# A change to a kernel

A Trainium2 kernel in raw Bass. Each change is traced through the code before it is run; then its result is given, and at the end why.

## The inputs

From the reference program:

~~~python
kernel_name = 'mk_gnn_preln_d2_gnn_r8_45eb65'
~~~

The reference program's inputs, by name, type and shape:

~~~text
x: float32 [12500, 64]
src: int32 [200000]
dst: int32 [200000]
edge_attr_64: float32 [200000, 64]
L0_gnn_W1l: float32 [64, 64]
L0_gnn_W1r: float32 [64, 64]
L0_gnn_b1: float32 [64]
L0_gnn_W2l: float32 [64, 64]
L0_gnn_W2r: float32 [64, 64]
L0_gnn_b2: float32 [64]
L1_gnn_W1: float32 [192, 64]
L1_gnn_b1: float32 [64]
L1_gnn_W2: float32 [64, 64]
L1_gnn_b2: float32 [64]
~~~

## The kernel

This version passes the check below. Parts that the changes do not touch are left out, as marked.

~~~python
from contextlib import ExitStack
import concourse.bass as bass
from concourse import mybir
P = 128
N = 12500
E = 200000
D = 64
D1 = D + 1
BT = 30
BE = BT * P
NB = -(-E // BE)
FULL = E // BE
REST = E - FULL * BE
W = P
W_SHIFT = 7
WINDOWS = N // W + 1
ROWS = WINDOWS * W
LAST = N - (WINDOWS - 1) * W
GW = 7
GROUPS = WINDOWS // GW
SW = 2 * W
SW_SHIFT = 8
SRC_WINDOWS = -(-N // SW)
GU = 7
NG = SRC_WINDOWS // GU
# ... lines 26 to 29 left out
FETCHED = 2
RB = 2
ET = 6
ES = BT // ET
SUB = ET * P
REST_P = REST // ET
REST_T = REST - REST_P * ET
LAG = 2
CH = 8
ZC = 1264
PT = 10
# ... lines 41 to 44 left out
PARTS = 3
# ... lines 46 to 54 left out
U32 = mybir.dt.uint32
# ... lines 56 to 58 left out
class Own:
    def __init__(self, nc, own, name):
        self.nc, self.own, self.name, self.all = nc, own, name, []
    def tmp(self, s, shape, dt=F32):
        return self.own.enter_context(self.nc.sbuf_tensor(f"{self.name}_{s}", shape, dt))
    def psum(self, s, shape, dt=F32):
        return self.own.enter_context(self.nc.psum_tensor(f"{self.name}_{s}", shape, dt))
    def sem(self, s):
        self.all.append(self.own.enter_context(self.nc.semaphore(f"{self.name}_{s}")))
        return self.all[-1]
    def clear(self):
        for sem in self.all:
            self.nc.gpsimd.sem_clear(sem)
    def sems(self, *names):
        return [self.sem(s) for s in names]
def several(n, make, s, *a):
    return [make(f"{s}{h}", *a) for h in range(n)]
def pair(make, s, *a):
    return several(2, make, s, *a)
def wait_alone(eng, sem, value):
    if not isinstance(value, int):
        value = eng.to_reg(value)
    eng.wait_ge(sem, 1)
    eng.wait_ge(sem, value)
def link(eng, ins, sem, value):
    ins.then_inc(sem, 1)
    eng.wait_ge(sem, value)
# ... lines 86 to 104 left out
def norm_vector(dve, k, s, part_ready, between=None):
    n = WINDOWS // s.parts
    for i in range(s.parts):
# ... lines 108 to 110 left out
        dve.scalar_tensor_tensor(k.centred[:, part, :], wide(s.sum[:, part], 2, [P, n, D]), -1.0 / D, k.x[:, part, :],
                                 ALU.mult, ALU.add).then_inc(s.centred, 1)
# ... lines 113 to 119 left out
    dve.tensor_scalar(s.var[:], s.var[:], 1.0 / D, EPS, ALU.mult, ALU.add).then_inc(s.var_ready, 1)
# ... lines 121 to 135 left out
class Norm:
    def __init__(self, k, o):
        self.parts = 7
        self.square = k.own
        self.sum, self.var, self.root, self.rough, self.fix = (o.tmp(t, [P, WINDOWS]) for t in ("sum", "var", "root", "rough", "fix"))
        self.step, self.centred, self.squared, self.var_ready, self.root_ready = o.sems("step", "centred", "squared", "var_ready", "root_ready")
def constants(nc, ctx, k):
    def sb(name, shape, dt=F32):
        return ctx.enter_context(nc.sbuf_tensor(name, shape, dt))
    def dram(name, shape, dt=F32):
        return nc.dram_tensor(name, shape, dt).ap()
    def sem(name):
        return ctx.enter_context(nc.semaphore(name))
    k.got_landed = several(NG, sem, "got_landed")
    k.missed_landed = {name: [sem(f"{name}_{what}_landed") for what in ("got", "other", "attr")] for name in ("missed1", "missed2", "missed3")}
# ... lines 151 to 153 left out
    k.iota = sb("iota", [P, SW])
    k.iota_b, k.nodes_b = sb("iota_b", [P, P], BF16), sb("nodes_b", [P, SW], BF16)
# ... lines 156 to 162 left out
    k.edge_attr_w = sb("edge_attr_w", [P, 2, D])
# ... lines 164 to 166 left out
    k.block_row = sb("block_row", [1, (1 + ES) * NB], I32)
    k.extra = sb("extra", [1, 1], I32)
    k.first_row = sb("first_row", [P, NG, FETCHED])
    k.place = sb("place", [P, NB, BT], U16)
    k.slot_src = sb("slot_src", [P, NB, SRC_WINDOWS], BF16)
    k.slot_dst = sb("slot_dst", [P, NB, SRC_WINDOWS], BF16)
    k.x = sb("x", [P, WINDOWS, D])
    k.rstd = sb("rstd", [P, WINDOWS])
    k.inv_count = sb("inv_count", [P, WINDOWS])
    k.acc = sb("acc", [P, WINDOWS + 2, D1])
# ... lines 177 to 183 stand in the diff
    k.sorted = dram("sorted_edges", [RB * RING_ROWS, D])
def setup(nc, k, io):
    with ExitStack() as own:
        o = Own(nc, own, "setup")
        norm_own = Own(nc, own, "norm0")
        norm = Norm(k, norm_own)
        spare = k.parts[0:NB].rearrange("q w i d -> q (w i d)").bitcast(F32)
        ids = [spare[:, 0:BE].bitcast(I32), k.acc[0:NB].rearrange("q w d -> q (w d)")[:, 0:BE].bitcast(I32)]
# ... lines 192 to 198 stand in the diff
        lowest, beyond = (o.tmp(s, [NB, ES], I32) for s in ("lowest", "beyond"))
        offset_i, reach_i = o.tmp("offset_i", [P, NB], I32), o.tmp("reach_i", [P, NB, ES], I32)
        reach = o.tmp("reach", [P, NB, ES])
        w_ps = o.psum("w_ps", [D, 8, D])
        ids_ps = pair(o.psum, "ids_ps", [P, AT, NB])
        tile_groups = [(t, min(t + AT, BT)) for t in range(0, BT, AT)]
        half = len(tile_groups)
        pieces = ((0,), (1, 2), (3, 4), (5, 6))
        x_landed = several(len(pieces), o.sem, "x_landed")
        ids_landed, ids_stored = ([o.sem(f"{s}_{what}") for s in ("src", "dst")] for what in ("landed", "stored"))
        cleared, ids_cleared, x_cleared, masks, w_landed, dst_float, src_float, relative, ids_turned, ids_kept = o.sems(
            "cleared", "ids_cleared", "x_cleared", "masks", "w_landed", "dst_float", "src_float", "relative", "ids_turned", "ids_kept")
        blocks_made, blocks_stored, offset_landed, row_landed, zeros_stored, w_turned, step, d_rows_made, d_rows_stored = o.sems(
# ... lines 212 to 216 left out
        def _(sp):
            most = NB // 16 * 16
            def load_ids(name, to, landed):
                for part in (slice(0, most), slice(most, FULL)):
                    sp.dma_start(to[part], io[name][part.start * BE:part.stop * BE].rearrange("(q e) -> q e", e=BE)).then_inc(landed, 16)
                sp.dma_start(to[FULL:NB, 0:REST], io[name][FULL * BE:E].rearrange("(q e) -> q e", q=1)).then_inc(landed, 16)
            def store(to, of, stored):
                for part in (slice(0, most), slice(most, FULL), slice(FULL, NB)):
                    sp.dma_start(to[part], of[part]).then_inc(stored, 16)
# ... lines 226 to 228 left out
            n = WINDOWS // norm.parts
# ... lines 230 to 239 left out
            for to, v in ((k.blocks[0], first), (k.blocks[1], offset), (k.pieces[0], lowest), (k.pieces[1], beyond)):
                sp.dma_start(to.rearrange("(q a) -> q a", q=NB), v[:]).then_inc(blocks_stored, 16)
            sp.wait_ge(blocks_stored, 16 * 4)
            sp.dma_start(offset_i[:], k.blocks[1:2, :].to_broadcast([P, NB])).then_inc(offset_landed, 16)
            sp.dma_start(reach_i[:].rearrange("p b j -> p (b j)"), k.pieces[1:2, :].to_broadcast([P, NB * ES])).then_inc(offset_landed, 16)
# ... lines 245 to 250 left out
            for stored in ids_stored:
                sp.wait_ge(stored, 16 * 3)
        @block.scalar
        def _(act):
            for i, name in enumerate(("L0_gnn_W1l", "L0_gnn_W1r", "L0_gnn_W2l", "L0_gnn_W2r")):
                act.dma_start(w_rows[:, i, :], io[name]).then_inc(w_landed, 16)
# ... lines 257 to 259 left out
            for to, name in ((k.conv_b[0], "L0_gnn_b1"), (k.conv_b[1], "L0_gnn_b2"), (k.edge_b1, "L1_gnn_b1")):
                act.dma_start(to[:], io[name].rearrange("(a d) -> a d", a=1).to_broadcast([P, D])).then_inc(w_landed, 16)
# ... lines 262 to 264 left out
            for i in range(2):
                act.dma_start(k.edge_attr_w[i * D:(i + 1) * D, i, :], w1[2 * D:3 * D, :]).then_inc(w_landed, 16)
            act.dma_start(windows_of_rows(k.b_table[ROWS:ROWS + SW, :]), zeros[:]).then_inc(zeros_stored, 16)
            def keep_ids(i):
                for g in range(i * half, (i + 1) * half):
                    t0, t1 = tile_groups[g % half]
                    to = (dst_f, src_i)[g // half]
# ... lines 272 to 300 left out
        def _(pe):
            pe.wait_ge(masks, 3)
            pe.wait_ge(w_landed, 16 * 13)
            for i in range(4):
                mm = pe.transpose(w_ps[:, i, :], w_rows[:, i, :], k.ident[0:D, 0:D])
            mm.then_inc(w_turned, 1)
            for g in range(2 * half):
# ... lines 308 to 314 left out
                for t in range(t0, t1):
                    mm = pe.transpose(ids_ps[g % 2][:, t - t0, :], ids_f[1 - g // half].rearrange("q (j p t) -> q j t p", j=ES, t=ET)[:, t // ET, t % ET, :],
                                      k.ident[0:NB, 0:NB])
                mm.then_inc(ids_turned, 1)
        @block.vector
        def _(dve):
            dve.memset(ids[1][32:NB, REST:], N).then_inc(ids_cleared, 1)
            dve.memset(ids[0][32:NB, REST:], NONE * SW).then_inc(ids_cleared, 1)
# ... lines 323 to 330 left out
            dve.sem_inc(cleared, 1)
# ... lines 332 to 334 left out
            link(dve, dve.tensor_reduce(lowest_f[:], dst.rearrange("q (j e) -> q j e", j=ES), AX, ALU.min), step, 2)
            link(dve, dve.tensor_reduce(least_f[:], lowest_f[:], AX, ALU.min), step, 3)
            dve.tensor_scalar(beyond_f[:], lowest_f[:], least_f[:, 0:1], None, ALU.subtract)
            dve.tensor_scalar(dst, dst, least_f[:, 0:1], 1.0, ALU.subtract, ALU.add).then_inc(relative, 1)
# ... lines 339 to 347 left out
            def keep_weights():
# ... lines 349 to 351 left out
                for to, mask in ((k.ident_b, k.ident), (k.before_b, ones)):
                    dve.tensor_copy(to[:], mask[:])
                dve.tensor_copy(k.iota_b[:], k.iota[:, 0:P])
                dve.tensor_scalar(k.nodes_b[:], k.iota[:], 1.0, None, ALU.add)
# ... lines 356 to 359 left out
            link(dve, dve.tensor_scalar(reach[:], reach_i[:], float(W), float(SW), ALU.add, ALU.min), step, 5)
            to = dst_f.rearrange("p b (j t) -> p (b j) t", j=ES)
            link(dve, dve.tensor_tensor(to, to, wide(reach[:].rearrange("p b j -> p (b j)"), 2, [P, NB * ES, ET]), ALU.is_gt), step, 6)
            dve.wait_ge(ids_kept, 2 * half)
            link(dve, dve.tensor_scalar(window_i[:], src_i[:], SW_SHIFT, None, ALU.arith_shift_right), step, 7)
            dve.scalar_tensor_tensor(k.src_window, dst_f, float(NONE), window_i[:], ALU.mult, ALU.add)
            link(dve, dve.tensor_scalar(src_i[:], src_i[:], SW - 1, None, ALU.bitwise_and), step, 8)
            dve.tensor_scalar(k.src_no, src_i[:], 1, None, ALU.add)
            dve.tensor_scalar(k.shift_to[:], offset_i[:], k.part_no[:, 0:1], None, ALU.add)
def project(nc, k, name, depth, weights, feed, relu, table, keep, steps=False, out=None, resident=False):
    with ExitStack() as own:
# ... lines 371 to 383 stand in the diff
            own.callback(o.clear)
# ... lines 385 to 391 stand in the diff
                    if n >= lag:
                        stage(g - lag, (h - lag) % 2, used + (h - lag) // 2, n if n == MANY else n - lag)
            in_rings(eng, GROUPS, 2, body, rounds=2)
            for late in range(1, 1 + max(lag for _, lag in stages)):
                for stage, lag in stages:
                    if lag >= late:
                        g = last + late - lag
                        stage(g, g % 2, g // 2, MANY)
        @block.vector
        def _(dve):
            def put(g, h, used, n):
                if n >= 2:
# ... lines 404 to 409 stand in the diff
                        dve.wait_ge(stored[h], 16 * used)
                    keep(dve, rows_ps[h][:, 0:GW, 0:cols], g, rows[h], step).then_inc(kept, 1)
                    return
                dve.wait_ge(first_ready, g + 1)
                dve.tensor_tensor(left[h][:], rows_ps[h][:, 0:GW, 0:D], rows_of(g, h)[:, :, 0, :], ALU.subtract)
                keep(dve, rows_ps[h][:, 0:GW, D:cols], g, None, step).then_inc(kept, 1)
            def third_part(g, h, used, n):
                dve.wait_ge(second_ready, g + 1)
                dve.tensor_tensor(rows_of(g, h)[:, :, 2, :], left[h][:], rows_of(g, h)[:, :, 1, :], ALU.subtract).then_inc(rows_ready, 1)
            if not split:
                staggered(dve, (put, 0), (take, 2))
            else:
                staggered(dve, (put, 0), (third_part, 3), (take, 2))
        @block.tensor
        def _(pe):
            def turn(g, h, used, n):
                wait_alone(pe, staged, g + 1)
                if n >= 2:
                    wait_alone(pe, h_t_ready, g - 1)
                for i in range(GW):
                    mm = pe.transpose(turn_ps[h][0:depth, i, :], stage[h][:, i, :], k.ident[:])
                mm.then_inc(turned, 1)
            def products(g, h, used, n):
# ... lines 433 to 438 stand in the diff
            staggered(pe, (turn, 1), (products, 2))
        @block.scalar
        def _(act):
            def turn_back(g, h, used, n):
                act.wait_ge(turned, g + 1)
# ... lines 444 to 458 stand in the diff
        if stored is None:
            return
        @block.sync
# ... lines 462 to 473 stand in the diff
                for h in range(2):
                    body(2 * i + h, h, i, MANY)
            for g in (last - 1, last):
                body(g, g % 2, g // 2, MANY)
            for h in range(2):
                sp.wait_ge(stored[h], 16 * (GROUPS // 2) + (16 if out is not None and h == last % 2 else 0))
class Sorting:
    def __init__(self, k, o):
        self.k = k
        self.member, self.planes = o.tmp("member", [P, BT, SRC_COLS], BF16), o.tmp("planes", [P, BT, 2, SRC_COLS], BF16)
        self.number = pair(o.tmp, "number", [P, 3, BT, QUAD], BF16)
        self.earlier, self.tile_rows = o.tmp("earlier", [BT, SRC_WINDOWS], BF16), o.tmp("tile_rows", [BT, BT, P], BF16)
# ... lines 486 to 490 left out
        self.row = o.tmp("slot_row", [SRC_WINDOWS, P], BF16)
        self.count_ps, self.rank_ps, self.slot_ps = o.psum("count_ps", [P, 512]), o.psum("rank_ps", [P, 512]), o.psum("slot_ps", [P, 512])
        self.row_ps = o.psum("row_ps", [P, 1024], BF16)
        self.numbered, self.member_made, self.planes_made, self.counted, self.earlier_kept, self.ranked, self.ranks_kept, self.chosen_made = o.sems(
            "numbered", "member_made", "planes_made", "counted", "earlier_kept", "ranked", "ranks_kept", "chosen_made")
        self.rank_taken, self.rank_kept, self.rank_spread, self.hot_made, self.scattered, self.slots_taken, self.row_turned, self.row_made = o.sems(
            "rank_taken", "rank_kept", "rank_spread", "slot_hot_made", "scattered", "slots_taken", "row_turned", "row_made")
        self.tables_made, self.row_stored, self.missed_summed, self.step = o.sems("tables_made", "row_stored", "missed_summed", "sort_step")
    def spread_numbers(self, act, c, h, n):
        if n >= 2:
            wait_alone(act, self.planes_made, c - 1)
        act.copy(self.number[h][:].rearrange("p i t q -> p (i t) q"),
                 wide(self.k.numbers[:, bass.ds(c, 1)].rearrange("p c i t -> p (c i t)"), 2, [P, 3 * BT, QUAD])).then_inc(self.numbered, 1)
# ... lines 504 to 518 left out
    def count(self, pe, c, n):
# ... lines 520 to 522 left out
        for t in range(BT):
            mm = pe.matmul(self.count_ps[0:BT, 0:SRC_WINDOWS], self.k.later_tile[:, BT - 1 - t:2 * BT - 1 - t], self.member[:, t, 0:SRC_WINDOWS],
                           start=(t == 0), stop=(t == BT - 1))
        mm.then_inc(self.counted, 1)
    def keep_earlier(self, act, c, n):
# ... lines 528 to 530 left out
        act.copy(self.earlier[:], self.count_ps[0:BT, 0:SRC_WINDOWS]).then_inc(self.earlier_kept, 1)
    def prefix(self, pe, c, n, j):
# ... lines 533 to 539 left out
        to = self.rank_ps[:, 0:PT * SRC_WINDOWS].rearrange("p (t w) -> p t w", w=SRC_WINDOWS)
        pe.matmul(to, self.k.before_b[:], self.member[:, j * PT:(j + 1) * PT, 0:SRC_WINDOWS], start=True, stop=False, skip_group_check=True)
        for t in tiles:
            mm = pe.matmul(to[:, t - j * PT, :], self.tile_rows[:, t, :], self.earlier[:], start=False, stop=(t == tiles[-1]), skip_group_check=True)
        mm.then_inc(self.ranked, 1)
    def keep_ranks(self, act, c, n, j):
# ... lines 546 to 548 left out
        act.copy(self.ranks[:, j * PT:(j + 1) * PT, :].rearrange("p t w -> p (t w)"), self.rank_ps[:, 0:PT * SRC_WINDOWS]).then_inc(self.ranks_kept, 1)
# ... lines 550 to 552 left out
    def sum_chosen(self, dve, c, n):
# ... lines 554 to 556 left out
        dve.tensor_reduce(self.rank[:], self.ranks[:], AX, ALU.add).then_inc(self.rank_taken, 1)
    def keep_rank(self, act, c):
        wait_alone(act, self.rank_taken, c + 1)
        act.copy(self.rank_of[:, bass.ds(c, 1), :].rearrange("p c t -> p (c t)"), self.rank[:]).then_inc(self.rank_kept, 1)
# ... lines 561 to 571 left out
    def scatter(self, pe, c, n, j):
# ... lines 573 to 577 left out
        to = self.slot_ps[:, 0:2 * SRC_WINDOWS].rearrange("p (i w) -> p i w", i=2)
        for t in range(j * PT, (j + 1) * PT):
            mm = pe.matmul(to, self.hot[:, t, :], self.planes[:, t, :, 0:SRC_WINDOWS], start=(t == 0), stop=(t == BT - 1))
        if j == PIECES - 1:
            mm.then_inc(self.scattered, 1)
# ... lines 583 to 626 left out
def conv(nc, k, name, sorting):
    with ExitStack() as own:
        o = Own(nc, own, name)
        cols = D1 if sorting else D
# ... lines 631 to 638 left out
        rows = several(bufs, o.tmp, "rows", [P, 2, PARTS * D + 2], BF16)
# ... lines 640 to 644 left out
        rows_ps, sums = several(banks, o.psum, "rows_ps", [P, 512]), pair(o.psum, "sums", [P, 512])
        got, index = [o.tmp(f"got{g}", [P, n, PARTS * D + 2], BF16) for g, n in enumerate(fetched)], pair(o.tmp, "index", [P, NG, FETCHED], U32)
# ... lines 647 to 682 left out
        def _(sp):
# ... lines 684 to 693 left out
            if not sorting:
                sp.wait_ge(zero_made, 1)
                to = k.sorted.rearrange("(p r) d -> p (r d)", p=P)
# ... lines 697 to 738 left out
        def _(pe):
            def expand(b, h, n, i):
# ... lines 741 to 745 left out
                for u in range(u0, u1):
                    at = (u - u0) * PARTS * D
                    for v in range(2):
                        mm = pe.matmul(rows_ps[(bs * h + i) % banks][:, at:at + PARTS * D], hot_t[(h + g) % 2][:, v, u * P:(u + 1) * P],
                                       k.parts[:, 2 * (GU * g + u) + v].rearrange("p i d -> p (i d)"), start=(v == 0), stop=(v == 1))
                mm.then_inc(expanded, 1)
            def reduce(b, h, n, i):
# ... lines 753 to 761 left out
                for u, row in here:
                    for v in range(2):
                        mm = pe.matmul(sums[h][:, v * wide_cols:(v + 1) * wide_cols], hot_d[(h + g) % 2][:, u, v * P:(v + 1) * P], row,
# ... lines 765 to 767 left out
            def move(b, n):
# ... lines 769 to 771 left out
                to = [moved_ps[:, v * cols:(v + 2) * cols] for v in range(2)]
# ... lines 773 to 819 left out
        def _(act):
# ... lines 821 to 825 left out
            def take_dst(b, h, n):
# ... lines 827 to 831 left out
                if not sorting:
# ... lines 833 to 836 left out
                    act.copy(index[h][:], row_of[:, bass.ds(b, 1)].rearrange("p b g f -> p (b g) f")).then_inc(index_made, 1)
# ... lines 838 to 868 left out
        def _(dve):
# ... lines 870 to 872 left out
            def make_hot(b, h, n, g):
# ... lines 874 to 885 left out
                same_number(dve, hot_d[hot], k.nodes_b[:] if sorting else nodes_ps[:, 0:SW // 2].bitcast(BF16), dst_of[h], g).then_inc(hot_d_made, 1)
            def take(b, h, n):
# ... lines 888 to 892 left out
                dve.tensor_reduce(block_sum[:, :, 0:D], both[:, :, 0:PARTS * D].rearrange("p v (i d) -> p v d i", i=PARTS), AX, ALU.add).then_inc(summed, 1)
            def add(b, n):
# ... lines 895 to 899 left out
                dve.tensor_tensor(part, part, moved_ps[:, 0:3 * cols].rearrange("p (v d) -> p v d", v=3), ALU.add).then_inc(added, 1)
# ... lines 901 to 912 left out
            def second(b, h, n):
                m = n if n == MANY else n + 2
                for g in range(3, NG):
# ... lines 916 to 919 left out
                    if g == 4 and n >= 1:
                        add(b - 1, n if n == MANY else n - 1)
# ... lines 922 to 934 left out
            if not sorting:
                link(dve, dve.tensor_copy(nodes_ps[:, 0:SW // 2], k.nodes_b[:].bitcast(F32)), nodes_kept, 1)
                units = k.slot_src[:].rearrange("p b (g u) -> p b g u", u=GU)[:, :, :, GU - FETCHED:GU]
                dve.tensor_tensor(row_of[:], units, wide(k.first_row[:], 1, [P, NB, NG, FETCHED]), ALU.add).then_inc(rows_numbered, 1)
                make_hot(0, 0, 0, 0)
            in_turn(dve, first, second)
            take(NB - 1, (NB - 1) % 2, MANY)
            add(NB - 1, MANY)
            if sorting:
                s.count_missed(dve)
def sum_edges(nc, k, edge_attr):
    with ExitStack() as own:
# ... lines 947 to 954 stand in the diff
        totals = pair(o.tmp, "totals", [P, GU, D1])
        src_of = pair(o.tmp, "src_of", [P, SRC_WINDOWS, QUAD], BF16)
        attr_ps, rows_ps, nodes_ps = o.psum("attr_ps", [P, 4, P]), pair(o.psum, "rows_ps", [P, CH, D]), o.psum("nodes_ps", [P, 512])
        a_ps, sums = pair(o.psum, "a_ps", [P, CH, D]), pair(o.psum, "sums", [P, 512])
        attr_landed, dst_landed, b_landed, scattered = (several(ES, o.sem, s) for s in ("attr_landed", "dst_landed", "b_landed", "scattered"))
        edges_landed, row_landed = several(NG, o.sem, "edges_landed"), several(NG, o.sem, "row_landed")
        turned, attr_ready, hot_b_made, product, rows_ready, index_made = o.sems("turned", "attr_ready", "hot_b_made", "product", "rows_ready", "index_made")
        split, a_first, a_second, src_ready, rest_landed, nodes_kept = o.sems("split", "a_first", "a_second", "src_ready", "rest_landed", "nodes_kept")
        hot_t_made, expanded, totaled, totals_kept, hot_made, summed, added = o.sems(
# ... lines 964 to 966 left out
        def in_turn(eng, slot, step=None, blocks=2):
            def first(b, h, n):
                if step is not None:
# ... lines 970 to 995 left out
        def one_on(b, h, j):
            to = (b, h, j + 1) if j + 1 < ES else (b + 1, 1 - h, 0)
            return to if placed(to[0], to[2]) else None
        @block.sync
        def _(sp):
            last = edge_attr[FULL * BE:FULL * BE + REST_P * ET, :].rearrange("(p t) d -> p (t d)", t=ET)
            rest = edge_attr[FULL * BE + REST_P * ET:E, :].rearrange("(p t) d -> p (t d)", p=1)
            most = REST_P // 16 * 16
            def load(b, h, n, j):
                if n >= 1:
                    sp.wait_ge(turned, ES * (b - 1) + j + 1)
                if isinstance(b, int) and b == NB - 1:
                    sp.dma_start(attr[j][REST_P:REST_P + 1, 0:REST_T * D], rest).then_inc(rest_landed, 16)
                    sp.dma_start(attr[j][most:REST_P, :], last[most:REST_P, :]).then_inc(rest_landed, 16)
                    sp.wait_ge(rest_landed, 32)
                    sp.dma_start(attr[j][0:most, :], last[0:most, :]).then_inc(attr_landed[j], 16)
                else:
                    sp.dma_start(attr[j][:], edge_attr[0:FULL * BE, :].rearrange("(p t) d -> p (t d)", t=ET)[bass.ds((ES * b + j) * P, P), :]).then_inc(attr_landed[j], 16)
                if n >= 1:
                    sp.wait_ge(product, ES * (b - 1) + j + 1)
                least = sp.value_load(k.block_row[0:1, bass.ds(ES * b + (NB + j), 1)], min_val=0, max_val=N)
                sp.dma_start(b_win[j][:], k.b_table[bass.ds(least, P), :]).then_inc(b_landed[j], 16)
                if n >= 1:
                    sp.wait_ge(hot_b_made, ES * (b - 1) + j + 1)
                sp.dma_start(dst_row[j][:], k.dst_rows[bass.ds(b, 1), j * ET * P:(j + 1) * ET * P].to_broadcast([P, ET * P])).then_inc(dst_landed[j], 16)
            def take(b, h, n, j):
                at = b - LAG
                if j == 0:
                    for s in range(ES):
                        sp.wait_ge(scattered[s], 16 * ET * (at + (1 if placed(at, s) else 0)))
                sp.wait_ge(hot_t_made, NG * at + j + 1)
                sp.dma_start(slot_row[j][:], k.slot_rows[bass.ds(at, 1), j * GU * P:(j + 1) * GU * P].to_broadcast([P, GU * P])).then_inc(row_landed[j], 16)
                sp.wait_ge(totaled, NG * at + j + 1)
                sp.dma_start(edges[j][:], k.sorted[h * RING_ROWS:h * RING_ROWS + SLOTS, :].rearrange("(i w) d -> i w d", w=SRC_WINDOWS)[:, j * GU:(j + 1) * GU, :]).then_inc(edges_landed[j], 16)
            def slot(b, h, n, j):
                if j < ES and placed(b, j):
# ... lines 1032 to 1036 left out
        def _(pool):
            def slot(b, h, n, j):
                if j >= ES or not placed(b, j):
# ... lines 1040 to 1045 left out
                wait_alone(pool, rows_ready, ES * b + j + 1)
                used = REST_P + 1 if isinstance(b, int) and b == NB - 1 else P
                for t in range(ET):
                    at = j * ET + t
                    pool.indirect_dma_start(k.sorted, bass.IndirectOffsetOnAxis(ap=index[h][0:used, at:at + 1], axis=0), rows[j][0:used, t, :], None).then_inc(scattered[j], 16)
            in_turn(pool, slot)
            for s in range(ES):
                pool.wait_ge(scattered[s], 16 * ET * (NB if placed(NB - 1, s) else NB - 1))
        @block.tensor
        def _(pe):
            pe.sem_inc(expanded, 2)
            pe.sem_inc(summed, 4)
            def turn(b, h, n, j):
                q = ES * b + j
                pe.wait_ge(attr_landed[j], 16 * (b + 1))
                if n >= 1 or j >= 1:
                    pe.wait_ge(attr_ready, q)
                for i in range(ET // 2):
                    mm = pe.transpose(attr_ps[:, i, :], attr[j][:, i * P:(i + 1) * P], k.ident[:])
                mm.then_inc(turned, 1)
            def products(b, h, n, j):
                q = ES * b + j
                to = (h + j) % 2
# ... lines 1069 to 1082 stand in the diff
                pe.wait_ge(hot_t_made, number + 1 + NG)
                pe.wait_ge(totals_kept, number - 1 + NG + 1)
                for u in range(GU):
                    for v in range(2):
                        for i in range(PARTS):
                            mm = pe.matmul(a_ps[at][:, u, :], hot_t[at][:, v, u * P:(u + 1) * P], k.parts[:, 2 * (GU * j + u) + v, i, :],
                                           start=(v == 0 and i == 0), stop=(v == 1 and i == PARTS - 1))
                mm.then_inc(expanded, 1)
            def sum_up(b, g, at):
# ... lines 1092 to 1094 left out
                for w in range(2 * GU):
# ... lines 1096 to 1098 left out
                    to = sums[half][:, (w % GU) * D1:(w % GU + 1) * D1]
                    mm = pe.matmul(to, hot[at][:, u, v * P:(v + 1) * P], totals[at][:, u, :], start=True, stop=True, skip_group_check=True)
                    if w % GU == GU - 1:
                        mm.then_inc(summed, 1)
            def slot(b, h, n, j):
                if j < ES and placed(b, j):
                    if n == 0 and j == 0:
                        turn(0, 0, 0, 0)
                    if one_on(b, h, j) is not None:
# ... lines 1108 to 1119 left out
        def _(act):
            def turned_back(b, h, n, j):
                q = ES * b + j
                act.wait_ge(turned, q + 1)
                if n >= 1 or j >= 2:
                    act.wait_ge(product, q - 1)
                act.copy(attr_t[(h + j) % 2][:], attr_ps[:, 0:ET // 2, :]).then_inc(attr_ready, 1)
            def rest(b, h, n, j):
                q = ES * b + j
                act.wait_ge(product, q + 1)
                if n >= 1:
                    act.wait_ge(scattered[j], 16 * ET * b)
                act.copy(rows[j][:], rows_ps[(h + j) % 2][:, 0:ET, :]).then_inc(rows_ready, 1)
# ... lines 1133 to 1137 left out
            def split_first(i):
                part = slice(i * GW, (i + 1) * GW)
                act.copy(k.parts[:, part, 0, :], own_a[:, part, :]).then_inc(a_first, 1)
            def split_second(i):
                part = slice(i * GW, (i + 1) * GW)
                act.wait_ge(split, 2 * i + 1)
                act.copy(k.parts[:, part, 1, :], left[i % 2][:]).then_inc(a_second, 1)
            def step(b, h, n):
                at = b - LAG
                if n >= LAG and after(b, n, 0, 0)[0]:
                    wait_alone(act, hot_made, NG * at + 1)
                    act.copy(src_of[h][:], wide(k.slot_src[:, bass.ds(at, 1), :].rearrange("p b w -> p (b w)"), 2, [P, SRC_WINDOWS, QUAD])).then_inc(src_ready, 1)
# ... lines 1150 to 1169 left out
        def _(dve):
# ... lines 1171 to 1173 left out
            dve.sem_inc(totaled, NG)
            dve.sem_inc(hot_t_made, NG)
            dve.sem_inc(totals_kept, NG + 1)
            dve.sem_inc(hot_made, NG + 1)
            dve.sem_inc(added, 2)
            def make_hot_b(b, h, n, j):
                q = ES * b + j
                dve.wait_ge(dst_landed[j], 16 * (b + 1))
                if n >= 1 or j >= 2:
                    dve.wait_ge(product, q - 1)
                dve.tensor_scalar(hot_b[(h + j) % 2][:], dst_row[j][:], k.node_of[:, 0:1], None, ALU.is_equal).then_inc(hot_b_made, 1)
            def make_index(b, h, n):
                if n >= 2:
                    for s in range(ES):
                        dve.wait_ge(scattered[s], 16 * ET * (b - 1))
                dve.tensor_scalar(index[h][:], k.place[:, bass.ds(b, 1), :].rearrange("p b t -> p (b t)"), float(h * RING_ROWS), None, ALU.add).then_inc(index_made, 1)
            def split_rest(i):
                part = slice(i * GW, (i + 1) * GW)
                dve.wait_ge(a_first, i + 1)
                dve.tensor_tensor(left[i % 2][:], own_a[:, part, :], k.parts[:, part, 0, :], ALU.subtract).then_inc(split, 1)
                dve.wait_ge(a_second, i + 1)
                dve.tensor_tensor(k.parts[:, part, 2, :], left[i % 2][:], k.parts[:, part, 1, :], ALU.subtract).then_inc(split, 1)
# ... lines 1196 to 1202 left out
            def add_edges(b, g, at):
# ... lines 1204 to 1206 left out
                dve.tensor_tensor(a_ps[at][:, 0:GU, :], a_ps[at][:, 0:GU, :], edges[g][:], ALU.add).then_inc(totaled, 1)
            def make_hot(b, h, g, at):
# ... lines 1209 to 1212 left out
                same_number(dve, hot[at], nodes_ps[:, 0:SW // 2].bitcast(BF16), src_of[h], g).then_inc(hot_made, 1)
            def add_sums(b, g):
                number = NG * b + g
                for half in range(2):
# ... lines 1217 to 1219 left out
                    dve.tensor_tensor(part, part, sums[half][:, 0:GU * D1].rearrange("p (w d) -> p w d", d=D1), ALU.add).then_inc(added, 1)
# ... lines 1221 to 1223 left out
            def slot(b, h, n, j):
# ... lines 1225 to 1230 left out
                if j < ES and placed(b, j) and one_on(b, h, j) is not None:
# ... lines 1232 to 1243 left out
                if n == 1 and j == NG - 1:
                    dve.wait_ge(split, 2 * GROUPS)
# ... lines 1246 to 1251 left out
            for g in (NG - 2, NG - 1):
                add_sums(NB - 1, g)
def add_missed(nc, k, name, io, table, cols, edges):
    with ExitStack() as own:
        o = Own(nc, own, name)
        half, per_bank = SRC_WINDOWS, GU
        src_i, dst_i, key = (o.tmp(s, [P, BT], I32) for s in ("src_i", "dst_i", "key"))
# ... lines 1259 to 1265 stand in the diff
        attr_ps = o.psum("attr_ps", [P, 512])
        table_stored, tables_made, ids_landed, ids_taken, index_made = o.sems("table_stored", "tables_made", "ids_landed", "ids_taken", "index_made")
        got_landed, other_landed, attr_landed = k.missed_landed[name]
        rows_taken = o.sem("rows_taken")
        turned, attr_ready, attr_product, spread_made, product, cleared, added, counted, step = o.sems(
            "turned", "attr_ready", "attr_product", "spread_made", "product", "cleared", "added", "counted", "step")
        per_tile = 10
# ... lines 1273 to 1277 left out
        def _(sp):
            with missing(sp):
                sp.dma_start(windows_of_rows(table), k.parts[:].rearrange("p w i d -> p w (i d)")).then_inc(table_stored, 16)
                sp.wait_ge(table_stored, 16)
                with sp.Fori(0, 2) as part:
                    with sp.Fori(0, NB) as b:
                        sp.wait_ge(ids_taken, part * NB + b + 1)
                        for i, to in enumerate((src_i, dst_i)):
                            sp.dma_start(to[:].rearrange("p (j t) -> p j t", j=ES), k.ids[i, bass.ds(b, 1), :].rearrange("a (j p t) -> (a p) j t", j=ES, t=ET)).then_inc(ids_landed, 16)
        @block.gpsimd
        def _(pool):
            with missing(pool):
                pool.iota(edge_no[:], [[SUB, ES], [1, ET]], base=0, channel_multiplier=ET, allow_small_or_imprecise_dtypes=True)
                pool.iota(block_start[:], [[BE, NB]], base=0, channel_multiplier=0, allow_small_or_imprecise_dtypes=True).then_inc(tables_made, 1)
                pool.wait_ge(table_stored, 16)
                with pool.Fori(0, 2) as part:
                    with pool.Fori(0, NB) as b:
                        number = part * NB + b
                        wait_alone(pool, index_made, number + 1)
                        for t in range(BT):
# ... lines 1298 to 1304 stand in the diff
            with missing(pe):
                with pe.Fori(0, 2) as part:
                    wait_alone(pe, cleared, part + 1)
                    with pe.Fori(0, NB) as b:
                        for t in range(BT):
                            tile = (part * NB + b) * BT + t
                            if edges:
                                pe.wait_ge(attr_landed, tile * 16 + 16)
                                pe.transpose(attr_ps[:, 0:P], attr[:], k.ident[:]).then_inc(turned, 1)
                                pe.wait_ge(attr_ready, tile + 1)
                                pe.matmul(attr_ps[:, P:P + D], attr_t[:], k.edge_attr_w[0:D, 0, :], start=True, stop=True).then_inc(attr_product, 1)
                            pe.wait_ge(spread_made, tile + 1)
                            for i, bank in enumerate(banks):
                                mm = pe.matmul(bank[:, 0:per_bank * cols], hot_node[:], spread[:, i * per_bank:(i + 1) * per_bank, :].rearrange("p w d -> p (w d)"),
                                               start=False, stop=False, skip_group_check=True)
                            mm.then_inc(product, 1)
        @block.vector
        def _(dve):
            with missing(dve):
                dve.memset(row[:], 1.0)
                dve.memset(attr[:], 0.0)
                dve.wait_ge(tables_made, 1)
                dve.sem_inc(ids_taken, 1)
                dve.sem_inc(rows_taken, 1)
                with dve.Fori(0, 2) as part:
# ... lines 1330 to 1332 left out
                    with dve.Fori(0, NB) as b:
# ... lines 1334 to 1336 left out
                        dve.tensor_scalar(row_no[:], src_i[:], ROWS - 1, None, ALU.min)
                        dve.tensor_scalar(other_no[:], dst_i[:], ROWS - 1, None, ALU.min)
                        dve.tensor_scalar(attr_no[:], edge_no[:], block_start[:, bass.ds(b, 1)], float(E - 1), ALU.add, ALU.min).then_inc(index_made, 1)
                        link(dve, dve.tensor_scalar(real[:], src_i[:], N, None, ALU.is_lt), step, done + 1)
                        link(dve, dve.scalar_tensor_tensor(missed[:], k.place[:, bass.ds(b, 1), :].rearrange("p b t -> p (b t)"), float(SLOTS), real[:], ALU.is_ge, ALU.mult), step, done + 2)
                        of = src_i if edges else dst_i
                        link(dve, dve.tensor_scalar(key[:], of[:], W_SHIFT, None, ALU.arith_shift_right), step, done + 3)
                        link(dve, dve.tensor_copy(key_window[:], key[:]), step, done + 4)
                        link(dve, dve.tensor_scalar(key[:], of[:], W - 1, None, ALU.bitwise_and), step, done + 5)
                        link(dve, dve.tensor_copy(key_node[:], key[:]), step, done + 6)
                        dve.sem_inc(ids_taken, 1)
                        for t in range(BT):
                            tile, at = number * BT + t, done + 6 + per_tile * t
                            dve.wait_ge(got_landed, tile * 16 + 16)
                            link(dve, dve.tensor_tensor(rest[:], got[:, 1, :], got[:, 2, :], ALU.add), step, at + 1)
# ... lines 1352 to 1360 stand in the diff
                                dve.wait_ge(attr_product, tile + 1)
                                link(dve, dve.tensor_tensor(row[:, 0:D], row[:, 0:D], attr_ps[:, P:P + D], ALU.add), step, at + 7)
                                link(dve, dve.tensor_scalar(row[:, 0:D], row[:, 0:D], 0.0, None, ALU.max), step, at + 8)
                            else:
                                dve.sem_inc(step, 6)
                            dve.sem_inc(rows_taken, 1)
                            dve.tensor_scalar(hot_node[:], k.iota[:, 0:P], key_node[:, t:t + 1], missed[:, t:t + 1], ALU.is_equal, ALU.mult)
                            link(dve, dve.tensor_scalar(hot_window[:], k.iota[:, bass.ds(part * half, half)], key_window[:, t:t + 1], None, ALU.is_equal), step, at + 9)
                            dve.tensor_tensor(spread[:], wide(row[:, 0:cols], 1, [P, half, cols]), wide(hot_window[:], 2, [P, half, cols]), ALU.mult).then_inc(spread_made, 1)
                            dve.wait_ge(product, tile + 1)
                            dve.sem_inc(step, 1)
                    for i, bank in enumerate(banks):
                        to = k.acc[:, bass.ds(part * half + i * per_bank, per_bank), 0:cols]
                        last = dve.tensor_tensor(to, to, bank[:, 0:per_bank * cols].rearrange("p (w d) -> p w d", d=cols), ALU.add)
                    link(dve, last, added, part + 1)
            if cols == D1:
                link(dve, dve.tensor_scalar(k.inv_count[:], k.acc[:, 0:WINDOWS, D], 1.0, None, ALU.max), counted, 1)
                dve.reciprocal(k.inv_count[:], k.inv_count[:])
def second_norm(nc, k, acc):
    with ExitStack() as own:
        o = Own(nc, own, "norm1")
        norm, mean_ready, x_ready = Norm(k, o), o.sem("mean_ready"), o.sem("x_ready")
        block = own.enter_context(nc.Block())
        @block.vector
        def _(dve):
            def part_ready(i, part):
                dve.wait_ge(mean_ready, i + 1)
                link(dve, dve.tensor_tensor(k.x[:, part, :], k.x[:, part, :], norm.square[:, part, :], ALU.add), x_ready, i + 1)
            norm_vector(dve, k, norm, part_ready)
        @block.gpsimd
        def _(pool):
            n = WINDOWS // norm.parts
            for i in range(norm.parts):
# ... lines 1394 to 1398 left out
def group(g):
    return bass.ds(g * GW, GW)
def program(nc, io, out):
    k = Core()
    shape = [P, GW, D]
    with ExitStack() as ctx:
# ... lines 1405 to 1408 left out
        def keep_own(bias):
            def keep(dve, part, g, rows, step):
                return dve.tensor_tensor(k.own[:, group(g), :], part, wide(bias[:], 1, shape), ALU.add)
# ... lines 1412 to 1458 left out
~~~

## The check

Each version is built for the chip and then run in the instruction-level simulator with its race detector on. The run must end, and the outputs must be finite and agree with the reference within bounds. A version can fail by a data race, a semaphore race, a deadlock, NaN or inf, wrong values, a read of memory that it has not written, or a refusal by the build. The simulator fills memory that was never written with NaN and refuses most reads of bytes that still belong to an earlier tile.

## Change 1, to the kernel above

~~~diff
--- before.py
+++ after.py
@@ -177,7 +177,7 @@
     k.parts = sb("parts", [P, WINDOWS, PARTS, D], BF16)
     k.parts_table = dram("parts_table", [ROWS, PARTS * D], BF16)
     k.ids = dram("ids", [2, NB, BE], I32)
-    k.b_table = dram("b_table", [ROWS + SW, PARTS * D], BF16)
+    k.b_table = dram("b_table", [ROWS + SW, D])
     k.slot_rows = dram("slot_rows", [NB, SLOTS], BF16)
     k.dst_rows = dram("dst_rows", [NB, BE], BF16)
     k.blocks, k.pieces = dram("blocks", [2, NB], I32), dram("pieces", [2, NB * ES], I32)
@@ -192,7 +192,7 @@
         ids_f = [k.acc[0:NB].rearrange("q w d -> q (w d)")[:, 0:BE], spare[:, BE:2 * BE]]
         d_rows = o.tmp("d_rows", [NB, BT, P], BF16)
         dst_f, src_i, window_i = o.tmp("dst_f", [P, NB, BT])[:], o.tmp("src_i", [P, NB, BT], I32), o.tmp("window_i", [P, NB, BT], I32)
-        zeros, w_rows = o.tmp("zeros", [P, 2, PARTS * D], BF16), o.tmp("w_rows", [D, 4, D])
+        zeros, w_rows = o.tmp("zeros", [P, 2, D]), o.tmp("w_rows", [D, 4, D])
         ones = o.tmp("ones", [P, P])
         least_f, lowest_f, beyond_f = o.tmp("least_f", [NB, 1]), o.tmp("lowest_f", [NB, ES]), o.tmp("beyond_f", [NB, ES])
         least, first, offset = (o.tmp(s, [NB, 1], I32) for s in ("least", "first", "offset"))
@@ -371,13 +371,13 @@
         o = Own(nc, own, name)
         cols = weights.shape[-1]
         stage, h_t = pair(o.tmp, "stage", [P, GW, depth]), pair(o.tmp, "h_t", [depth, GW, P])
-        split = resident or table is not None
+        split, halves = resident, table is not None and not resident
         if not resident:
-            rows = pair(o.tmp, "rows", [P, GW, PARTS, D], BF16) if split else pair(o.tmp, "rows", [P, GW, D])
+            rows = pair(o.tmp, "rows", [P, GW, D])
         left = pair(o.tmp, "left", [P, GW, D]) if split else (None, None)
         turn_ps, rows_ps = pair(o.psum, "turn_ps", [P, GW + 1, P]), pair(o.psum, "rows_ps", [P, GW + 1, P])
         staged, turned, h_t_ready, product, kept = o.sems("staged", "turned", "h_t_ready", "product", "kept")
-        first_ready, second_ready, rows_ready = o.sems("first_ready", "second_ready", "rows_ready") if split else (None, None, None)
+        first_ready, second_ready, rows_ready = o.sems("first_ready", "second_ready", "rows_ready") if split else (None, None, o.sem("rows_ready"))
         step = o.sem("step") if steps else None
         stored = pair(o.sem, "stored") if table is not None or not resident else None
         if resident:
@@ -385,7 +385,7 @@
         block = own.enter_context(nc.Block())
         last = GROUPS - 1
         def rows_of(g, h):
-            return k.parts[:, group(g)] if resident else rows[h][:]
+            return k.parts[:, group(g)]
         def staggered(eng, *stages):
             def body(g, h, used, n):
                 for stage, lag in stages:
@@ -404,6 +404,10 @@
                     dve.wait_ge(turned, g - 1)
                 feed(dve, stage[h], g, step).then_inc(staged, 1)
             def take(g, h, used, n):
+                if halves:
+                    dve.wait_ge(product, g + 1)
+                    keep(dve, rows_ps[h][:, 0:GW, D:cols], g, None, step).then_inc(kept, 1)
+                    return
                 if not split:
                     dve.wait_ge(product, g + 1)
                     if n >= 2:
@@ -433,6 +437,8 @@
                 pe.wait_ge(h_t_ready, g + 1)
                 if n >= 2:
                     pe.wait_ge(kept, g - 1)
+                    if halves:
+                        pe.wait_ge(rows_ready, g - 1)
                 for i in range(GW):
                     mm = pe.matmul(rows_ps[h][:, i, 0:cols], h_t[h][:, i, :], weights[:], start=True, stop=True)
                 mm.then_inc(product, 1)
@@ -444,15 +450,20 @@
                 if n >= 2:
                     act.wait_ge(product, g - 1)
                 act.activation(h_t[h][:], turn_ps[h][0:depth, 0:GW, :], ACT.Relu if relu else ACT.Copy).then_inc(h_t_ready, 1)
+            def keep_rows(g, h, used, n):
+                act.wait_ge(product, g + 1)
+                if n >= 2:
+                    act.wait_ge(stored[h], 16 * used)
+                act.copy(rows[h][:], rows_ps[h][:, 0:GW, 0:D]).then_inc(rows_ready, 1)
             def first_part(g, h, used, n):
                 act.wait_ge(product, g + 1)
-                if n >= 2 and not resident:
-                    act.wait_ge(stored[h], 16 * used)
                 act.copy(rows_of(g, h)[:, :, 0, :], rows_ps[h][:, 0:GW, 0:D]).then_inc(first_ready, 1)
             def second_part(g, h, used, n):
                 act.wait_ge(kept, g + 1)
                 act.copy(rows_of(g, h)[:, :, 1, :], left[h][:]).then_inc(second_ready, 1)
-            if not split:
+            if halves:
+                staggered(act, (turn_back, 1), (keep_rows, 2))
+            elif not split:
                 staggered(act, (turn_back, 1))
             else:
                 staggered(act, (turn_back, 1), (second_part, 3), (first_part, 2))
@@ -462,12 +473,12 @@
         def _(sp):
             to = windows_of_rows(out[0:(WINDOWS - 1) * W, :] if out is not None else table[0:ROWS, :])
             def body(g, h, used, n):
-                sp.wait_ge(rows_ready if split else kept, g + 1)
+                sp.wait_ge(rows_ready if table is not None else kept, g + 1)
                 if out is not None and isinstance(g, int) and g == last:
                     sp.dma_start(to[:, g * GW:WINDOWS - 1, :], rows[h][:, 0:GW - 1, :]).then_inc(stored[h], 16)
                     sp.dma_start(out[(WINDOWS - 1) * W:N, :], rows[h][0:LAST, GW - 1, :]).then_inc(stored[h], 16)
                 else:
-                    sp.dma_start(to[:, bass.ds(g * GW, GW), :], rows_of(g, h).rearrange("p w i d -> p w (i d)") if split else rows[h][:]).then_inc(stored[h], 16)
+                    sp.dma_start(to[:, bass.ds(g * GW, GW), :], rows_of(g, h).rearrange("p w i d -> p w (i d)") if resident else rows[h][:]).then_inc(stored[h], 16)
             for g in range(2):
                 body(g, g, 0, g)
             with sp.Fori(1, GROUPS // 2 - 1) as i:
@@ -947,8 +958,8 @@
         o = Own(nc, own, "edge")
         acc, sub = k.acc, ET * D
         attr, dst_row, rows = (several(ES, o.tmp, s, shape, dt) for s, shape, dt in (("attr", [P, sub], F32), ("dst_row", [P, ET * P], BF16), ("rows", [P, ET, D], F32)))
-        attr_t, hot_b = pair(o.tmp, "attr_t", [P, ET // 2, P]), pair(o.tmp, "hot_b", [P, ET * P], BF16)
-        b_win, index = several(ES, o.tmp, "b_win", [P, PARTS * D], BF16), pair(o.tmp, "index", [P, BT], U32)
+        attr_t, hot_b = pair(o.tmp, "attr_t", [P, ET // 2, P]), pair(o.tmp, "hot_b", [P, ET * P])
+        b_win, index = several(ES, o.tmp, "b_win", [P, D]), pair(o.tmp, "index", [P, BT], U32)
         edges, slot_row = several(NG, o.tmp, "edges", [P, GU, D]), several(NG, o.tmp, "slot_row", [P, GU * P], BF16)
         hot_t, hot = pair(o.tmp, "hot_t", [P, 2, GU * P], BF16), pair(o.tmp, "hot", [P, GU, SW])
         left = pair(o.tmp, "left", [P, GW, D])
@@ -1069,14 +1080,12 @@
                 pe.wait_ge(attr_ready, q + 1)
                 if n >= 1 or j >= 2:
                     pe.wait_ge(rows_ready, q - 1)
-                for t in range(ET):
-                    pe.matmul(rows_ps[to][:, t, :], attr_t[to][:, t // 2, :], k.edge_attr_w[:, t % 2, :], start=(t == 0), stop=False, skip_group_check=True)
+                for i in range(ET // 2):
+                    pe.matmul(rows_ps[to][:, 2 * i:2 * i + 2, :], attr_t[to][:, i, :], k.edge_attr_w[:], start=(i == 0), stop=False, skip_group_check=True)
                 pe.wait_ge(hot_b_made, q + 1)
                 pe.wait_ge(b_landed[j], 16 * (b + 1))
                 for t in range(ET):
-                    for i in range(PARTS):
-                        mm = pe.matmul(rows_ps[to][:, t, :], hot_b[to][:, t * P:(t + 1) * P], b_win[j][:, i * D:(i + 1) * D],
-                                       start=False, stop=(t == ET - 1 and i == PARTS - 1), skip_group_check=True)
+                    mm = pe.matmul(rows_ps[to][:, t, :], hot_b[to][:, t * P:(t + 1) * P], b_win[j][:], start=False, stop=(t == ET - 1), skip_group_check=True)
                 mm.then_inc(product, 1)
             def expand(b, h, j):
                 number, at = NG * (b - LAG) + j, (h + j) % 2
@@ -1259,7 +1268,7 @@
         row_no, other_no, attr_no = (o.tmp(s, [P, BT], U32) for s in ("row_no", "other_no", "attr_no"))
         real, missed, key_window, key_node = (o.tmp(s, [P, BT]) for s in ("real", "missed", "key_window", "key_node"))
         edge_no, block_start = o.tmp("edge_no", [P, BT]), o.tmp("block_start", [P, NB])
-        got, other, attr = o.tmp("got", [P, PARTS, D], BF16), o.tmp("other", [P, PARTS, D], BF16), o.tmp("attr", [P, P])
+        got, other, attr = o.tmp("got", [P, PARTS, D], BF16), o.tmp("other", [P, D]), o.tmp("attr", [P, P])
         attr_t, rest, row = o.tmp("attr_t", [D, P]), o.tmp("rest", [P, D]), o.tmp("row", [P, D1])
         hot_node, hot_window, spread = o.tmp("hot_node", [P, P]), o.tmp("hot_window", [P, half]), o.tmp("spread", [P, half, cols])
         banks = several(half // per_bank, o.psum, "bank", [P, 512])
@@ -1298,7 +1307,7 @@
                             wait_alone(pool, rows_taken, number * BT + t + 1)
                             pool.indirect_dma_start(got[:].rearrange("p i d -> p (i d)"), None, table, bass.IndirectOffsetOnAxis(ap=row_no[:, t:t + 1], axis=0)).then_inc(got_landed, 16)
                             if edges:
-                                pool.indirect_dma_start(other[:].rearrange("p i d -> p (i d)"), None, k.b_table, bass.IndirectOffsetOnAxis(ap=other_no[:, t:t + 1], axis=0)).then_inc(other_landed, 16)
+                                pool.indirect_dma_start(other[:], None, k.b_table, bass.IndirectOffsetOnAxis(ap=other_no[:, t:t + 1], axis=0)).then_inc(other_landed, 16)
                                 pool.indirect_dma_start(attr[:, 0:D], None, io["edge_attr_64"], bass.IndirectOffsetOnAxis(ap=attr_no[:, t:t + 1], axis=0)).then_inc(attr_landed, 16)
         @block.tensor
         def _(pe):
@@ -1352,9 +1361,8 @@
                             link(dve, dve.tensor_tensor(row[:, 0:D], rest[:], got[:, 0, :], ALU.add), step, at + 2)
                             if edges:
                                 dve.wait_ge(other_landed, tile * 16 + 16)
-                                link(dve, dve.tensor_tensor(rest[:], other[:, 1, :], other[:, 2, :], ALU.add), step, at + 3)
-                                link(dve, dve.tensor_tensor(rest[:], rest[:], other[:, 0, :], ALU.add), step, at + 4)
-                                link(dve, dve.tensor_tensor(row[:, 0:D], row[:, 0:D], rest[:], ALU.add), step, at + 5)
+                                dve.sem_inc(step, 2)
+                                link(dve, dve.tensor_tensor(row[:, 0:D], row[:, 0:D], other[:], ALU.add), step, at + 5)
                                 dve.wait_ge(turned, tile + 1)
                                 link(dve, dve.tensor_copy(attr_t[:], attr_ps[0:D, 0:P]), step, at + 6)
                                 dve.sem_inc(attr_ready, 1)
~~~

### Trace

1. The diff, hunk by hunk.
 - `k.b_table` goes from bf16 `[ROWS + SW, PARTS * D]` to fp32 `[ROWS + SW, D]`.
 - `zeros` in setup becomes fp32 `[P, 2, D]`.
 - `project`: `split` now means `resident`, and `halves` means a table without `resident`. `rows` is fp32 `[P, GW, D]`, `left` exists only for `split`, and `rows_ready` always exists.
 - `rows_of` returns only the `k.parts` slice.
 - DVE `take` gets a `halves` branch that waits on `product`.
 - PE `products` also waits on `rows_ready`.
 - ACT gets `keep_rows`, staggered with lag 2.
 - SP `body` waits on `rows_ready` for a table and stores `rows[h]`.
 - `sum_edges`: `hot_b` and `b_win` become fp32. The attribute product becomes three matmuls of 128 columns, and the window product one matmul per tile.
 - `add_missed`: `other` becomes fp32 `[P, D]`. Its DMA follows, and two linked adds become `dve.sem_inc(step, 2)`.

2. Constants. NB = 53, WINDOWS = 98, ROWS = 12544, GROUPS = 14, GW = 7, ET = 6. `zeros` holds 128 fp32 per partition. `k.b_table[ROWS:ROWS + SW, :]` is 256 rows of 64, or `[P, 2, 64]` through `windows_of_rows`. Shape and dtype agree. The memset of `zeros` is among the left-out lines and keeps the same name.

3. Is every table row written in the new format? SP stores `rows[h][:]` `[P, 7, 64]` fp32 to `to[:, bass.ds(g * GW, GW), :]`, for g = 0, 1, then the loop i = 1..5 (g = 2..11), then 12 and 13. That covers 98 windows. The call that passes the table is left out. The readers `b_win[j]` and `other` both use width D in fp32. Format closed by `b_win, index = several(ES, o.tmp, "b_win", [P, D])`.

4. Are the counts in `project` sound? `keep_rows(g)` waits `product >= g + 1` and from g = 2 `stored[h] >= 16 * used`. For g = 2, used = 1, so the store of group 0 must have landed before `rows[0]` is overwritten. For g = 13, h = 1, used = 6, six earlier odd groups are stored. SP waits `rows_ready >= g + 1` before it reads `rows[h]`. Both directions are ordered, and the final `16 * (GROUPS // 2)` = 112 matches seven stores per half.

5. Can PE overwrite `rows_ps[h]` too early? `products(2)` waits `kept >= 1` and `rows_ready >= 1`, so both readers of group 0 are done. `products(13)` waits for 12 of each, covering group 11. The write after read is closed by `pe.wait_ge(rows_ready, g - 1)`.

6. Is there a cycle? In round G, DVE does `put(G)`, then `take(G-2)`. PE does `turn(G-1)`, then `products(G-2)`. ACT does `turn_back(G-1)`, then `keep_rows(G-2)`. `products(G-2)` needs `turn_back(G-2)` from ACT's previous round and `kept`, `rows_ready` of G-4. `put(G)` needs `turned` of G-2, which PE issued in its previous round. Every wait points to an earlier stage, so no deadlock appears. A plain project allocates an unused `rows_ready`.

7. Do the two readers meet in one bank? Previously ACT `first_part` read columns 0:D, and DVE `take` began with `dve.wait_ge(first_ready, g + 1)`, so the ACT read finished before the DVE read. Now ACT runs `act.wait_ge(product, g + 1)` and `act.copy(rows[h][:], rows_ps[h][:, 0:GW, 0:D])`. DVE runs `dve.wait_ge(product, g + 1)` and `keep(dve, rows_ps[h][:, 0:GW, D:cols], g, None, step)`. `rows_ps[h]` is `[P, 8, 128]` fp32, or 4096 bytes: windows 0..3 in one bank and 4..6 in the next. Both engines start at window 0 on all partitions, in the same first bank.

8. Does any other wait separate them? For g = 0, `keep_rows` has no `stored` wait, and `take` has nothing beyond `product >= 1`. No semaphore passes from ACT's copy to DVE's keep or back; `rows_ready` goes to PE and SP, `kept` to PE. Each read takes 7 * 64 = 448 elements per partition, several hundred ns on either engine, while one `product` increment releases both. For g = 7 the picture is the same, and the `stored` wait for group 5 only delays ACT by chance. The bytes are disjoint (0:64 against 64:128 of each window), so there is no byte hazard. The Trainium skill's PSUM page states that any two different engines on one bank and quadrant at once raise `PSUM_COLLISION`, ScalarE read with VectorE read and disjoint columns included, and that the colliding reads return wrong data. This suspicion stays open as a fault: an unordered same-bank access.

9. `sum_edges` attribute product. `attr_t[:, i, :]` holds the 64 features of tiles 2i and 2i+1 on partitions 0..63 and 64..127. `edge_attr_w` has W at `[0:64, 0]` and `[64:128, 1]`. Its other blocks had to be zero already, since the old K = 128 product read them. The output `rows_ps[to][:, 2 * i:2 * i + 2, :]` is 128 columns in a 2 KiB bank. `start=(i == 0)` clears the bits, i = 1 and 2 overwrite columns 128..383, and the window matmuls then add. Sound.

10. Window product: `hot_b` and `b_win` are both fp32, output `[P, 64]`, six matmuls, last stop at t = 5. DVE writes `hot_b` as fp32 in SBUF from bf16 `dst_row`. `b_landed` and `hot_b_made` are still waited on. Space: `hot_b` grows by 3072 bytes and `b_win` shrinks by 6 * 128 = 768, so 2304 net. The persistent total cannot be formed from the printed lines.

11. `add_missed`: after at+2, `dve.sem_inc(step, 2)` brings 4, and the linked add brings 5 against `at + 5`. The add reads `other` after `other_landed` and before `dve.sem_inc(rows_taken, 1)`, so the next gather cannot overwrite it. The indirect DMA moves 64 fp32 per row, indices at most ROWS - 1. Closed.

12. Ranking. Arithmetic, shapes, counts and reuse all hold; fp32 carries the values at least as well as three bf16 parts. The one fault is step 7's: ACT and DVE read the same banks of `rows_ps[h]` after one common `product` wait, met already at group 0 and on practically every schedule. Doubt remains because both accesses are reads of disjoint bytes, and how the race detector treats two reads is not settled by the printed lines. SBUF growth of 2304 bytes is a lesser risk. The forecast is a PSUM bank conflict in the table projection.

Verdict before the run: it fails with a data race (chance of passing: 45 in 100).

### Result

The version failed with a data race.

~~~text
PsumBankConflict: PSUM bank conflict (core 0): Activation READ(edge_in_rows_ps0) and the earlier DVE READ(edge_in_rows_ps0) both use PSUM bank 4, partitions 0-31, and nothing orders them: the earlier instruction is DVE instruction #3334 and engine Activation is only synchronized with DVE instructions through #3332.
Prior Instruction I-12152 : DVE TensorTensor wait:S[edge_in_product]>=1 out=[dt.float32@acc_set:[[6500, 128], [1, 448]]] in=[dt.float32@edge_in_rows_ps0_set+64:[[1024, 128], [128, 7], [1, 64]], dt.float32@edge_b1_set:[[64, 128], [0, 7], [1, 64]]] op=AluOpType.add  update:S[edge_in_kept]++1
Current Instruction I-12368 : ACT TensorCopy wait:S[edge_in_product]>=1 out=[dt.float32@edge_in_rows0_set:[[448, 128], [1, 448]]] in=[dt.float32@edge_in_rows_ps0_set:[[1024, 128], [128, 7], [1, 64]]]  update:S[edge_in_rows_ready]++1
~~~

## Trying a fix

Step 7 found it, step 8 confirmed it: I-12152 (DVE #3334, `take`) and I-12368 (`keep_rows`) share bank 4 after `edge_in_product` >= 1; Activation is synchronized only through #3332. Repair: `keep_rows` waits for `kept`, which implies `product`; both halves stay direct reads.

~~~diff
--- before.py
+++ after.py
@@ -452,5 +452,5 @@
                 act.activation(h_t[h][:], turn_ps[h][0:depth, 0:GW, :], ACT.Relu if relu else ACT.Copy).then_inc(h_t_ready, 1)
             def keep_rows(g, h, used, n):
-                act.wait_ge(product, g + 1)
+                act.wait_ge(kept, g + 1)
                 if n >= 2:
                     act.wait_ge(stored[h], 16 * used)
~~~

`kept` reaches `g + 1` only after DVE has read its half, so ACT's read of the same banks follows it, and the product with it. PE still waits for both readers. DVE's `take` needs nothing from ACT's `keep_rows` of that group, so no cycle closes. No space or semaphore is added. What remains is a second fault in the fp32 window product or `add_missed`, which the stop may have hidden; their counts and shapes agree. Chance of passing: 86 in 100.

The patched version passed the check.

The run confirms that the message is gone and that the outputs agree; the patched version was not run on a chip. The patch cures the fault: ACT reads a group's banks only after DVE's read has completed. It gives up the overlap of these two reads, which the shared banks forbid, and no part of the change. The fp32 products passed with the rest, and no run tested them alone. The changed lines of `add_missed` stand under `with missing(...)`, whose definition is left out, so the printed lines do not show that the run executed them.

## Why change 1 failed

The rule comes from the message, "nothing orders them": two engines on one PSUM bank and partition quadrant need an order, reads included. Before the change `first_ready`, which ACT's copy incremented, held DVE back.

A chip would be harmed if the reads overlap: the Trainium skill's PSUM page says a ScalarE read with a VectorE read on one bank and quadrant raises `PSUM_COLLISION` and mostly returns wrong data.

The trace in hindsight. The forecast was right. Step 7 decided it, and step 8 found no semaphore between the two readers. Step 10 is false: "`b_win` shrinks by 6 * 128 = 768, so 2304 net". `several(ES, ...)` with ES = 30 // 6 = 5 gives 5 * 128 = 640, so the net growth is 3072 - 640 = 2432 bytes. Step 12 repeats it as "2304 bytes". The message settles step 12's doubt about two reads of disjoint bytes: the checker objects. The SBUF growth it ranked as a lesser risk stands in the patched version too, which builds. Step 9 inferred the zero blocks of `edge_attr_w` from the old K = 128 product; the lines that would show them zeroed are left out.

To carry over. When a change lets two engines access the same PSUM bank and partition quadrant after one common semaphore, check that one access waits for the other to complete, even where both are reads of different columns. Accesses to different banks or different quadrants need no such order.
